# A change to a kernel

A Trainium2 kernel in raw Bass. Each change is traced through the code before it is run; then its result is given, and at the end why.

## The inputs

From the reference program:

~~~python
kernel_name = 'mk_flamingo_gated_d2_seqx_r2_3e72f8'
~~~

The reference program's inputs, by name, type and shape:

~~~text
x: float32 [2, 2048, 512]
ctx_1024: float32 [2, 154, 512]
mask_BxSxS2_ik0: int32 [2, 2048, 154]
g_xattn: float32 [2]
g_ffn: float32 [2]
L0_xattn_wq_w: float32 [512, 512]
L0_xattn_wk_w: float32 [512, 512]
L0_xattn_wv_w: float32 [512, 512]
L0_xattn_dense_w: float32 [512, 512]
L0_xattn_wq_b: float32 [512]
L0_xattn_wk_b: float32 [512]
L0_xattn_wv_b: float32 [512]
L0_xattn_dense_b: float32 [512]
L0_ffn_W1: float32 [512, 2048]
L0_ffn_b1: float32 [2048]
L0_ffn_W2: float32 [2048, 512]
L0_ffn_b2: float32 [512]
L1_xattn_Wq: float32 [512, 512]
L1_xattn_bq: float32 [512]
L1_xattn_Wk: float32 [512, 512]
L1_xattn_bk: float32 [512]
L1_xattn_Wv: float32 [512, 512]
L1_xattn_bv: float32 [512]
L1_xattn_qn_scale: float32 [512]
L1_xattn_qn_bias: float32 [512]
L1_xattn_kn_scale: float32 [512]
L1_xattn_kn_bias: float32 [512]
L1_xattn_vn_scale: float32 [512]
L1_xattn_vn_bias: float32 [512]
L1_xattn_Wo: float32 [512, 512]
L1_xattn_bo: float32 [512]
L1_ffn_w1: float32 [512, 2048]
L1_ffn_b1: float32 [2048]
L1_ffn_w2: float32 [2048, 512]
L1_ffn_b2: float32 [512]
~~~

## The kernel

This version passes the check below. Parts that the changes do not touch are left out, as marked.

~~~python
import concourse.bass as bass
from concourse import mybir
from concourse.alu_op_type import AluOpType as ALU
from contextlib import ExitStack
from dataclasses import dataclass
import math
import numpy as np
DT = mybir.dt
F32, F32R, BF16, F16, I32 = DT.float32, DT.float32r, DT.bfloat16, DT.float16, DT.int32
ACT = mybir.ActivationFunctionType
AX = mybir.AxisListType
B, S, D = 2, 2048, 512
# ... lines 13 to 15 left out
KT = D // P
# ... lines 17 to 21 left out
NCH = B * CPB
# ... lines 23 to 58 left out
class Named:
# ... lines 60 to 65 left out
    def sb(self, name, shape, dt=F32):
        return self.ctx.enter_context(self.nc.sbuf_tensor(f"{self.prefix}_{name}", shape, dt))
    def ps(self, name, shape, dt=F32):
        return self.ctx.enter_context(self.nc.psum_tensor(f"{self.prefix}_{name}", shape, dt))
# ... lines 70 to 102 left out
class Front:
    def __init__(self, nc, ctx, pre, w, given):
        n, place = Named(nc, ctx, pre + "front"), Place(nc, pre + "front")
        self.nc, self.given = nc, given
        self.src = dict(ctx0=w["ctxT"][0], ctx1=w["ctxT"][1], wk=w["wk"], wv=w["wv"], wq=w["wq"], wd=w["wd"])
        base = dict(ctx=MIDDLE + 13 * T2, wk=KEYS_AT, wv=LAST, wq=0, wd=LAST)
# ... lines 109 to 112 left out
        self.parts = dict(ctx0=[(0, half)], ctx1=[(half, 2 * half)], wk=[(0, half), (half, 2 * half)],
                          wv=[(0, 2 * half)], wq=[(0, 2 * half)], wd=[(0, 2 * half)])
        self.order = ("wq", "wk", "ctx0", "ctx1", "wv", "wd") if given else \
            ("ctx0", "wk", "ctx1", "wv", "wq", "wd")
        self.loaded = {x: n.sem(f"{x}_in") for x in self.order}
        self.s_hi, self.s_lo = n.sem("s_hi"), n.sem("s_lo")
# ... lines 119 to 121 left out
    def after(self, name, half=-1):
        ahead = sum(len(self.parts[x]) for x in self.order[:self.order.index(name)])
        return ahead + (len(self.parts[name]) if half < 0 else half + 1)
# ... lines 125 to 133 left out
    def take_lo(self, dve, name):
        x = name.rstrip("01")
        for i, (a, b) in enumerate(self.parts[name]):
            dve.wait_ge(self.s_hi, self.after(name, i))
            self.nc.vector.tensor_tensor(self.lo[x][:, a:b], self.raw[x][:, a:b],
                                         self.hi[x][:, a:b].bitcast(F32), ALU.subtract).then_inc(self.s_lo, 1)
def layer_phase(nc, pre, w, ident, ident_bf, gate, gate_f, norm, place, x_in, front, ahead, src,
                mid, dst):
    with ExitStack() as ctx:
        n = Named(nc, ctx, pre + "lay")
        at = place.at
        keys = Keys(at("k_hi", KEYS_AT, [P, B, KT, KPAD], F32R),
                    at("k_lo", KEYS_AT + 5120, [P, B, KT, KPAD], F32R),
                    at("k_bd", BD_AT, [P, B, KT, GH, KEYS], F32R),
                    at("k_tail", KEYS_AT + 10240, [P, B, KT, SLOT]),
                    at("v_main", KEYS_AT + 18432, [P, B, D]),
                    at("v_tail", KEYS_AT + 22528, [P, B, KT, P]))
        ctx_v, wk_s, wv_s, wq, wd = (front.pair(x) for x in ("ctx", "wk", "wv", "wq", "wd"))
        ctx_v = [x[:, :].rearrange("p (b k c) -> p b k c", b=B, k=KT) for x in ctx_v]
        k_nat = at("k_nat", MIDDLE + 21 * T2, [P, 2 * B, D])
        v_nat = at("v_nat", LATE + 6 * T8, [P, B, D])
        kv_rows = at("kv_rows", LATE + 6 * T8 + 2 * T2, [P, 2, D])
        v_rows = at("v_rows", LATE + 3 * T8, [P, 2, D])
        k_all = at("k_all", LATE + 4 * T8, [P, B, KT, KPAD])
# ... lines 158 to 219 left out
        bank = [n.ps(f"bank{i}", [P, 512]) for i in range(2)]
# ... lines 221 to 224 left out
        s_lo = front.s_lo
# ... lines 226 to 237 left out
        xT_ps, xT_hi, xT_lo = n.sem("xT_ps"), n.sem("xT_hi"), n.sem("xT_lo")
# ... lines 239 to 250 left out
        cT_hi, cT_lo = n.sem("cT_hi"), n.sem("cT_lo")
# ... lines 252 to 266 left out
        given = front.given
        made = 1 if given else 0
# ... lines 269 to 282 left out
        def _(sp):
            def load(i):
                if i:
                    sp.wait_ge(xT_ps, KT * i)
                if i == last and given:
                    sp.wait_ge(front.stored, 16)
                if i == NCH + 1:
                    sp.wait_ge(stored, 16 * NCH)
                elif i >= NCH:
# ... lines 292 to 305 left out
            def load_residual(i):
                if i:
                    sp.wait_ge(stored, 16 * (i if i != NCH else last))
                else:
                    sp.wait_ge(v_placed, len(VT_RUNS) * B)
# ... lines 311 to 322 left out
            def weights(m):
                if m < 2:
                    sp.wait_ge(q_ps, KT * NCH)
                elif m < 10:
# ... lines 327 to 336 left out
            if not given:
                front.load(sp, "ctx0")
                front.load(sp, "wk")
                front.load(sp, "ctx1")
                load(0)
            sp.dma_start(kv_rows[:, 0, :], w["bk_rows"]).then_inc(k_rows_in, 16)
            front.load(sp, "wv")
            if not given:
                front.load(sp, "wq")
# ... lines 346 to 368 left out
            front.load(sp, "wd")
# ... lines 370 to 420 left out
        def _(pool):
# ... lines 422 to 481 left out
            if not given:
# ... lines 483 to 524 left out
        def _(act):
# ... lines 526 to 555 left out
            def v_tail_of(b):
                if norm:
                    act.wait_ge(v_ready, 2 * b + 2)
                else:
                    act.wait_ge(kv_bias, 4 + 2 * b + 2)
                for r, t, n in VT_RUNS:
                    a = P * t + DH * ((r - t) % GH)
                    if n == 1:
                        to = keys.v_tail[own_rows[r], b, t, a - P * t:a - P * t + DH]
                        v = v_nat[own_rows[r], b, a:a + DH]
                    else:
                        to, v = (x.rearrange("p (n c) -> p n c", n=n)[:, :, 0:DH] for x in (
                            keys.v_tail[own_rows[r], b].rearrange("p t c -> p (t c)")[:, a:a + (P - DH) * n],
                            v_nat[own_rows[r], b, a:a + (P - DH) * n]))
                    nc.scalar.activation(to, v, ACT.Copy).then_inc(v_placed, 1)
            def xT_front(i, ks):
                if i > NCH:
                    act.wait_ge(h_ps, MT * (i - NCH))
                for k in ks:
                    act.wait_ge(xT_ps, KT * i + k + 1)
                    nc.scalar.activation((xT if i < NCH else xTf)[0][:, k, :],
                                         (bank if i <= NCH else tr)[k % 2][:, :], ACT.Copy)\
                        .then_inc(xT_hi, 1)
# ... lines 579 to 609 left out
            def c_evict(it, t):
                act.wait_ge(c_ps, KT * it + t + 1)
                if it >= 2:
                    act.wait_ge(cT_lo, KT * (it - 2) + t + 1)
                nc.scalar.activation(c_sb[:, it % 2, t, :], values[:, :], ACT.Copy).then_inc(c_out, 1)
            def s_evict(it):
# ... lines 616 to 618 left out
                else:
                    act.wait_ge(k_lo, B)
                    act.wait_ge(bd_done, 2 * GH * B)
                nc.scalar.activation(s_sb[:, :], sums[:, :], ACT.Copy).then_inc(s_out, 1)
            def cT_back(it, ts):
                for t in ts:
                    act.wait_ge(c_normed, KT * it + t + 1)
                    nc.scalar.activation(cT[0][:, t, :], c_sb[:, it % 2, t, :], ACT.Copy)\
                        .then_inc(cT_hi, 1)
            def weights_hi(m):
                for i, ready in enumerate((w1_in, w2_in)):
                    act.wait_ge(ready[m % WB], 16 * (m // WB + 1))
                    nc.scalar.activation(tw_hi[m][:, i, :], tw_raw[m][:, i, :], ACT.Copy)\
                        .then_inc(w_hi, 1)
            def relu_hi(u):
                act.wait_ge(h_ps, u + 1)
                if u >= 2:
                    act.wait_ge(h_lo, u - 1)
                nc.scalar.activation(full[u % 2][:, :], hid[u % 2][:, :], ACT.Relu,
                                     bias=b1[:, u % MT:u % MT + 1]).then_inc(h_full, 1)
                act.wait_ge(h_full, u + 1)
                if u >= HB:
                    act.wait_ge(h_used, u - HB + 1)
                nc.scalar.activation(h[0][u % HB][:, :], full[u % 2][:, :], ACT.Copy)\
                    .then_inc(h_hi, 1)
            def gelu_ends(u):
                act.wait_ge(h_full, u + 1)
                if u >= 2:
                    act.wait_ge(dist, u - 1)
                nc.scalar.activation(grid[u % 2][:, :], full[u % 2][:, :], ACT.Identity,
                                     bias=grid_bias[:, 2:3]).then_inc(gridded, 1)
                act.wait_ge(gridded, u + 1)
                if u >= 2:
                    act.wait_ge(added, u - 1)
                if u >= AB:
                    act.wait_ge(h_lo, u - AB + 1)
                nc.scalar.activation(at_grid[u % AB][:, :], grid[u % 2][:, :], ACT.Gelu,
                                     bias=grid_bias[:, 0:1]).then_inc(ends, 1)
                nc.scalar.activation(at_next[u % 2][:, :], grid[u % 2][:, :], ACT.Gelu,
                                     bias=grid_bias[:, 1:2]).then_inc(ends, 1)
            def rounded_hi(u):
                act.wait_ge(added, u + 1)
                nc.scalar.activation(at_grid[u % AB][:, :], at_grid[u % AB][:, :], ACT.Identity,
                                     bias=grid_bias[:, 3:4]).then_inc(rounded, 1)
                act.wait_ge(rounded, u + 1)
                if u >= HB:
# ... lines 665 to 673 stand in the diff
            k_out_of(0)
            k_out_of(1)
            k_bd_of(0, (0, 1))
            if not norm:
                q_front(0, (2,))
            k_bd_of(0, (2, 3))
            if not norm:
                q_front(0, (3,))
            k_hi_of(0)
            if norm:
                act.wait_ge(zeroed, n_zero)
                q_front_norm(0, range(KT))
            k_hi_of(1)
            k_bd_of(1, range(GH))
            act.wait_ge(pick_done, 2)
            for it in range(NCH):
                more = it < last
                xT_front(it + 1, (0, 1))
# ... lines 692 to 699 stand in the diff
                    else:
                        relu_hi(0)
                exps_main(it, 0)
                if not norm:
                    if more:
                        q_front(it + 1, (1,))
                    else:
                        relu_hi(1)
                exps_main(it, 1)
                c_evict(it, 0)
                if more and not norm:
                    q_front(it + 1, (2, 3))
                exps_main(it, 2)
                c_evict(it, 1)
                exps_main(it, 3)
                if it:
# ... lines 716 to 731 stand in the diff
                    weights_hi(1)
            if norm:
                gelu_ends(0)
                gelu_ends(1)
            weights_hi(2)
            weights_hi(3)
            if norm:
                rounded_hi(0)
                rounded_hi(1)
            cT_back(last, range(KT))
            for m in range(2, MT):
                for mm in ((4, 5, 6) if m == 2 else (m + 4,)):
                    if mm < MT:
                        weights_hi(mm)
                if m == MT - 1:
                    xT_front(NCH + 1, (0, 1))
                if norm:
                    gelu_ends(m)
                else:
                    relu_hi(m)
                if m == MT - 1:
                    xT_front(NCH + 1, (2, 3))
                if norm and m > 2:
                    rounded_hi(m - 1)
            for f in range(1, NCH):
                for m in range(MT):
                    u = MT * f + m
                    turn = m == MT - 1 and f < last
                    if turn:
                        xT_front(NCH + f + 1, (0, 1))
                    if norm:
                        gelu_ends(u)
                    else:
                        relu_hi(u)
                    if turn:
                        xT_front(NCH + f + 1, (2, 3))
                    if norm:
                        rounded_hi(u - 1)
                    if ahead and f == last and m in (8, 10, 15):
                        for name in {8: ("wq",), 10: ("wk",), 15: ("ctx0", "ctx1")}[m]:
                            ahead.round_hi(act, name)
            if norm:
                rounded_hi(MT * NCH - 1)
# ... lines 775 to 782 left out
        def _(dve):
# ... lines 784 to 811 left out
            def xT_front(i, ks=range(KT)):
                to, ps = (xT if i < NCH else xTf), (bank if i <= NCH else tr)
                for k in ks:
                    dve.wait_ge(xT_hi, KT * i + k + 1)
                    nc.vector.tensor_tensor(to[1][:, k, :], ps[k % 2][:, :],
                                            to[0][:, k, :].bitcast(F32), ALU.subtract)\
                        .then_inc(xT_lo, 1)
# ... lines 819 to 866 left out
            def lo_of(it, t):
                dve.wait_ge(cT_hi, KT * it + t + 1)
                nc.vector.tensor_tensor(cT[1][:, t, :], c_sb[:, it % 2, t, :],
                                        cT[0][:, t, :].bitcast(F32), ALU.subtract).then_inc(cT_lo, 1)
# ... lines 871 to 938 left out
                dve.wait_ge(h_used, MT * f + MT)
                if f:
                    dve.wait_ge(yf_done, QT * f)
                for q in range(QT):
                    nc.vector.tensor_tensor(y_at[:, q, :], score[:, q, :], out_bias[:, :], ALU.add)\
                        .then_inc(y_bias, 1)
            def y_rounded(f, q):
                dve.wait_ge(y_bias, QT * f + q + 1)
                nc.vector.tensor_scalar(y_at[:, q, :], y_at[:, q, :], ROUND_256, ROUND_256, ALU.add,
                                        ALU.subtract).then_inc(y_round, 1)
                dve.wait_ge(y_round, QT * f + q + 1)
                if q == 0:
                    dve.wait_ge(xg_loaded, 16 * (NCH + f))
                nc.vector.scalar_tensor_tensor(xg[:, q, :], y_at[:, q, :], gate_f, xg[:, q, :],
                                               ALU.mult, ALU.add).then_inc(yf_done, 1)
            def kv_evict(u):
                if u == 0:
                    dve.wait_ge(k_rows_in, 48 if norm else 16)
                if u == 4:
                    dve.wait_ge(v_rows_in, 16)
                dve.wait_ge(kv_ps, u + 1)
                nc.vector.tensor_tensor(kv_to(u), kv_bank(u), kv_rows[:, u // 4, :], ALU.add)\
                    .then_inc(kv_bias, 1)
                if norm:
                    dve.wait_ge(kv_bias, u + 1)
                    nc.vector.bn_stats(kv_stats[:, u, :], kv_to(u)).then_inc(kv_st, 1)
                    dve.wait_ge(kv_st, u + 1)
                    nc.vector.bn_aggr(kv_mv[:, u, :], kv_stats[:, u, :]).then_inc(kv_agg, 1)
            def k_normalise(u):
                dve.wait_ge(kv_rs, u + 1)
                nc.vector.tensor_scalar(k_nat[:, u, :], k_nat[:, u, :], kv_mv[:, u, 0:1],
                                        kv_rstd[:, u:u + 1], ALU.subtract, ALU.mult).then_inc(k_norm, 1)
            def v_normalise(i):
                u = 4 + i
                dve.wait_ge(kv_rs, u + 1)
                dve.wait_ge(v_norm_in, 32)
                nc.vector.scalar_tensor_tensor(kv_to(u), kv_to(u), kv_mv[:, u, 0:1], v_rows[:, 0, :],
                                               ALU.subtract, ALU.mult).then_inc(v_scaled, 1)
                dve.wait_ge(v_scaled, i + 1)
                nc.vector.scalar_tensor_tensor(kv_to(u), kv_to(u), kv_rstd[:, u:u + 1], v_rows[:, 1, :],
                                               ALU.mult, ALU.add).then_inc(v_ready, 1)
            def k_lo_of(b):
                dve.wait_ge(k_hi, b + 1)
# ... lines 982 to 987 stand in the diff
                kv_evict(2)
                kv_evict(3)
            else:
                for name in ("ctx0", "wk", "ctx1"):
                    front.take_lo(dve, name)
                norm_stats(0)
                front.take_lo(dve, "wv")
                kv_evict(0)
                norm_apply(0)
                kv_evict(1)
# ... lines 998 to 1004 stand in the diff
                    k_normalise(u)
                mask_front(0)
                maskT_front(0, 0)
                maskT_front(0, 1)
                q_rows_front(0, (0, 1))
                norm_stats(1)
                q_rows_front(0, (2, 3))
                q_norm_stats(0)
                norm_apply(1)
                q_norm_apply(0)
                maskT_front(0, 2)
                kv_evict(4)
                maskT_front(0, 3)
                kv_evict(5)
                qT_front(0, range(KT))
            else:
                q_front(0, (0, 1))
                norm_stats(1)
                q_front(0, (2,))
                norm_apply(1)
                q_front(0, (3,))
            dve.wait_ge(kv_zeroed, 2)
            dve.wait_ge(ones_set, 1)
            for m in range(NM):
                max_of(0, m)
                if not norm:
                    if m in (4, 8, 12, 15):
                        kv_evict({4: 4, 8: 5, 12: 6, 15: 7}[m])
                    if m == 2:
                        k_lo_of(0)
                else:
                    if m == 1:
                        k_lo_of(0)
                    if m == 2:
                        maskT_front(0, 4)
                    if m in (4, 6):
                        v_normalise(m // 2 - 2)
                    if m in (8, 15):
                        kv_evict(6 + m // 15)
            for it in range(last):
                xT_front(it + 1)
                if it:
                    recip_of(it - 1)
                else:
                    k_lo_of(1)
                for half in ((0, 1), (2, 3)):
                    if norm:
                        q_rows_front(it + 1, half)
                    else:
                        q_front(it + 1, half)
                    if not norm and half[0] == 0:
                        norm_stats(it + 2)
                if norm:
                    q_norm_stats(it + 1)
                    norm_stats(it + 2)
                    q_norm_apply(it + 1)
                else:
# ... lines 1062 to 1070 stand in the diff
                    norm_apply(it + 2)
# ... lines 1072 to 1079 stand in the diff
                        qT_front(it + 1, (m,))
                    if m in (4, 6, 10, 13) and norm:
                        maskT_front(it + 1, {4: 1, 6: 2, 10: 3, 13: 4}[m])
                    if it and m in (7, 11, 14):
# ... lines 1084 to 1089 stand in the diff
                if norm:
                    round_hidden(u)
                else:
                    relu_lo(u)
            c_back(last - 1, (0, 1))
            c_back(last - 1, (2, 3))
            y_back(last - 1, 0)
            recip_of(last)
            if norm:
                gelu(0)
            y_back(last - 1, 1)
            if norm:
                gelu(1)
            y_back(last - 1, 2)
            if norm:
                rounded_lo(0)
            y_back(last - 1, 3)
            if norm:
                rounded_lo(1)
            c_back(last, (0, 1))
            c_back(last, (2, 3))
            for q in range(QT):
                weights_lo_late(2 + q)
                y_back(last, q)
            for u in range(2, MT * NCH):
                f, m = u // MT, u % MT
                turn = m == MT - 1 and f < last
                if norm:
                    if f and m == 0:
                        gelu_parts(u - 1)
                        rounded_lo(u - 2)
                        gelu_sum(u - 1)
                    if f and m == 1:
                        rounded_lo(u - 2)
                    round_hidden(u)
                    if u >= 4 and not (f and m < 2):
                        rounded_lo(u - 2)
                    if turn:
                        xT_front(NCH + f + 1, (0, 1))
                    if u >= 3 and not (f and m == 0):
                        gelu(u - 1)
                    if turn:
                        xT_front(NCH + f + 1, (2, 3))
                    if f and m == 1:
# ... lines 1134 to 1136 left out
                else:
                    if turn:
                        xT_front(NCH + f + 1, (0, 1))
                    relu_lo(u)
                    if turn:
                        xT_front(NCH + f + 1, (2, 3))
# ... lines 1143 to 1151 left out
                if ahead and f == last and m in (8, 11, 15):
                    for name in {8: ("wq",), 11: ("wk",), 15: ("ctx0", "ctx1")}[m]:
                        ahead.take_lo(dve, name)
# ... lines 1155 to 1173 left out
        def _(pe):
            q_free = q_filled if norm else q_lo
            def xT_front(i, ks):
                if i >= made:
                    pe.wait_ge(x_norm, QT * (i - made) + QT)
                to = bank if i <= NCH else tr
                for k in ks:
                    if k >= 2:
                        pe.wait_ge(xT_lo, KT * i + k - 1)
                    elif i == NCH + 1:
                        if k:
                            pe.wait_ge(recip_done, NCH)
                        else:
                            pe.wait_ge(c_out, KT * NCH)
                    elif i > NCH:
                        pe.wait_ge(xT_lo, KT * i + k - 1)
                    elif i >= 3:
                        pe.wait_ge(y_done, QT * (i - 3) + 3 + k)
                    elif i:
                        pe.wait_ge(q_free, KT * (i - 1) + 3 + k)
                        if i == 1:
                            pe.wait_ge(kv_bias, 7 + k)
                    for q in range(QT):
                        done = nc.tensor.transpose(to[k % 2][:, q * P:(q + 1) * P],
                                                   x_in[:, q, k * P:(k + 1) * P], ident[:, :])
                    done.then_inc(xT_ps, 1)
            def kv_part(u, k):
                b, side = u % 4 // 2, u % 2
                if u == 0 and k in (0, 2):
                    pe.wait_ge(s_lo, max(front.after("wk", k // 2), front.after("ctx0")))
                elif u in (2, 4) and k == 0:
                    pe.wait_ge(s_lo, front.after("ctx1" if u == 2 else "wv"))
                if u in (4, 5) and k == 0:
                    pe.wait_ge(k_out, 2 * u - 2)
                elif u > 5 and k == 0:
                    pe.wait_ge(q_free, u - 3)
                lhs = [x[:, b, k, side * P:(side + 1) * P] for x in ctx_v]
                rhs = [x[:, k * D:(k + 1) * D] for x in (wk_s if u < 4 else wv_s)]
                done = hi_lo_matmul(nc, kv_bank(u), lhs, rhs, k == 0, k == KT - 1)
                if k == KT - 1:
                    done.then_inc(kv_ps, 1)
            def kT_front(b):
                if norm:
                    pe.wait_ge(k_norm, 2 * b + 2)
                pe.wait_ge(kv_bias, 4)
                for t in range(KT):
                    to, at = kT_bank(b, t), (t % 2) * 256
                    nc.tensor.transpose(to[:, at:at + P], k_nat[:, 2 * b, t * P:(t + 1) * P], ident[:, :])
                    nc.tensor.transpose(to[:, at + P:at + KPAD],
                                        k_nat[0:SLOT, 2 * b + 1, t * P:(t + 1) * P],
                                        ident[0:SLOT, 0:SLOT]).then_inc(kT_ps, 1)
# ... lines 1225 to 1235 stand in the diff
                        else:
                            lhs = [x[:, k * D + t * P:k * D + (t + 1) * P] for x in wq]
                            rhs = [x[:, k, :] for x in xT]
                        done = hi_lo_matmul(nc, bank[t % 2][:, :], lhs, rhs, k == 0, k == KT - 1)
                    done.then_inc(q_ps, 1)
            def qT_front(it, ts):
                pe.wait_ge(q_norm, QT * it + QT)
                for t in ts:
                    if t >= 2:
                        pe.wait_ge(q_filled, KT * it + t - 1)
                    if it >= 2:
                        pe.wait_ge(c_normed, KT * (it - 2) + t + 1)
                    for q in range(QT):
                        done = nc.tensor.transpose(bank[t % 2][:, q * P:(q + 1) * P],
                                                   qn[:, q, t * P:(t + 1) * P], ident[:, :])
                    done.then_inc(qT_ps, 1)
            def max_of(it, m):
                t, q, b = m // QT, m % QT, it // CPB
                if m == 0 and norm:
                    pe.wait_ge(mask_done, it + 1)
                if q == 0:
                    pe.wait_ge(q_hi, KT * it + t + 1)
                if m >= 2:
                    pe.wait_ge(max_done, NM * it + m - 1)
                elif it:
                    pe.wait_ge(exp_done, NS * it)
                elif m:
                    pe.wait_ge(k_out, KT)
                if m == 0 and it % CPB == 0:
                    pe.wait_ge(bd_done, 2 * GH * (b + 1))
                for a in range(2):
                    to = score[:, 2 * (m % 2) + a, 0:2 * KEYS].rearrange("p (h k) -> p h k", h=2)
                    if norm:
                        nc.tensor.matmul(to, ident_bf[:, :], mask_add[:, q, :].unsqueeze(1)
                                         .broadcast_to([P, 2, KEYS]), start=True, stop=False)
                    done = nc.tensor.matmul(to, qT_of(it)[0][:, t, q * P:(q + 1) * P],
                                            keys.bd[:, b, t, 2 * a:2 * a + 2, :],
                                            start=not norm, stop=True)
                done.then_inc(max_ps, 1)
            def neg_front(it):
                pe.wait_ge(max_done, NM * it + NM)
                if it:
                    pe.wait_ge(s_out, it)
# ... lines 1279 to 1303 left out
            def scores_tail_max(it):
                pe.wait_ge(neg_done, it + 1)
                if it == 0:
                    pe.wait_ge(pick_done, 2)
                for t in range(KT):
                    for j in range(GH):
                        done = nc.tensor.matmul(score[slot(t, j), t, :], pick[own_rows[j], KT + t, slot(t, j)].bitcast(F32),
                                                negT[own_rows[j], :].bitcast(F32), start=False, stop=True,
                                                skip_group_check=True)
                    done.then_inc(score_ps, 1)
# ... lines 1314 to 1335 left out
            def values_of(it, t):
                b = it // CPB
                pe.wait_ge(exp_done, NS * it + KT + GH * (t + 1))
                if KT * it + t:
                    pe.wait_ge(c_out, KT * it + t)
                else:
                    pe.wait_ge(kv_bias, 8)
                if t == 0 and it % CPB == 0:
                    pe.wait_ge(v_placed, len(VT_RUNS) * (b + 1))
                for j in range(GH):
                    own = slice(DH * j, DH * (j + 1))
                    nc.tensor.matmul(values[own, :], keys.v_tail[:, b, t, own], p_tail[:, t, :],
                                     start=True, stop=False, skip_group_check=True)
                for j in range(GH):
                    head = GH * t + j
                    done = nc.tensor.matmul(values[DH * j:DH * (j + 1), :],
                                            keys.v_main[:, b, DH * head:DH * (head + 1)],
                                            p_main[:, t % 2, j, :], start=False, stop=True,
                                            skip_group_check=True)
                done.then_inc(c_ps, 1)
                if t == 0 and it:
                    pe.wait_ge(recip_done, it)
                for j in range(GH):
                    done = nc.tensor.matmul(sums[DH * j:DH * (j + 1), :], e_main[:, t, :],
                                            p_main[:, t % 2, j, :], start=t == 0,
                                            stop=t == KT - 1, skip_group_check=True)
                if t == 0:
                    for g in range(KT):
                        done = nc.tensor.matmul(sums[DH * g:DH * (g + 1), :], e_tail[:, :],
                                                p_tail[:, g, :], start=False, stop=False,
                                                skip_group_check=True)
                done.then_inc(p_used, 1)
            def sums_front(it):
                pe.wait_ge(s_out, it + 1)
                if it < last:
                    pe.wait_ge(neg_done, it + 2)
                for q in range(QT):
                    done = nc.tensor.matmul(sums[:, q * HEADS:(q + 1) * HEADS],
                                            s_sb[:, q * P:(q + 1) * P], gather[:, :],
                                            start=True, stop=True)
                done.then_inc(sT_ps, 1)
            def recips(it, ts):
                for t in ts:
                    pe.wait_ge(widened, KT * it + t + 1)
                    if t < 2 and it == last - 1:
                        pe.wait_ge(h_full, t + 1)
                    elif t < 2 and it + 2 < NCH:
                        pe.wait_ge(q_row if norm else q_lo, KT * (it + 2) + t + 3)
                    elif t < 2:
                        pe.wait_ge(y_done, QT * (it - 1) + 3 + t)
                    elif norm and it + 2 < NCH:
                        pe.wait_ge(q_filled, KT * (it + 2) + t - 1)
                    else:
                        pe.wait_ge(c_normed, KT * it + t - 1)
                    for q in range(QT):
                        done = nc.tensor.transpose(bank[t % 2][:, q * P:(q + 1) * P],
                                                   r_wide[:, t % RB, q, :],
                                                   ident[:, :])
# ... lines 1394 to 1403 stand in the diff
                    pe.wait_ge(q_filled, KT * (it + 2) + q + 3)
                done = hi_lo_matmul(nc, bank[q % 2][:, :], [x[:, k, q * P:(q + 1) * P] for x in cT],
                                    [x[:, k * D:(k + 1) * D] for x in wd], k == 0, k == KT - 1)
                if k == KT - 1:
                    done.then_inc(y_ps, 1)
            def first_product(u):
                f, m = u // MT, u % MT
                if f == 0:
                    if m < 2:
                        pe.wait_ge(w_lo, 2 * m + 2)
                    else:
                        pe.wait_ge(w_lo_late, 2 * m - 2)
                if u == 0:
                    pe.wait_ge(xT_lo, KT * NCH + KT)
                if u in (2, 3):
                    pe.wait_ge(y_done, QT * last + u + 1)
                if u >= 2:
                    pe.wait_ge(h_full, u - 1)
                for k in range(KT):
                    if m == 0 and f:
                        pe.wait_ge(xT_lo, KT * (NCH + f) + k + 1)
                    done = hi_lo_matmul(nc, hid[u % 2][:, :],
                                        [x[m][:, 0, k * P:(k + 1) * P] for x in (tw_hi, tw_lo)],
                                        [x[:, k, :] for x in xTf], k == 0, k == KT - 1)
                done.then_inc(h_ps, 1)
            def second_product(u):
                f, m = u // MT, u % MT
                if u == 0:
                    pe.wait_ge(exp_done, NS * NCH)
                pe.wait_ge(h_lo, u + 1)
                for q in range(QT):
                    if m == 0 and f:
                        pe.wait_ge(y_bias if norm else yf_done, QT * (f - 1) + q + 1)
                    done = hi_lo_matmul(nc, score[:, q, :],
                                        [x[u % HB][:, q * P:(q + 1) * P] for x in h],
                                        [x[m][:, 1, :] for x in (tw_hi, tw_lo)], m == 0, m == MT - 1)
                    if u == MT * NCH - 1:
# ... lines 1441 to 1450 stand in the diff
            q_front(0, (2, 3))
            if norm:
                for u in (4, 5):
                    for k in range(KT):
                        kv_part(u, k)
                qT_front(0, range(KT))
            for m in range(NM):
                max_of(0, m)
                if not norm:
                    kv_part(4 + m // KT, m % KT)
                elif m % 2 == 0:
                    kv_part(6 + m // (2 * KT), m // 2 % KT)
            for it in range(NCH):
                more = it < last
                xT_front(it + 1, (0,))
# ... lines 1466 to 1473 stand in the diff
                    q_front(it + 1, (0,))
                else:
                    first_product(0)
                scores_main(it, 0)
                if more:
                    q_front(it + 1, (1,))
                else:
                    first_product(1)
                scores_main(it, 1)
                values_of(it, 0)
                if more:
                    q_front(it + 1, (2, 3))
                scores_main(it, 2)
                values_of(it, 1)
# ... lines 1488 to 1505 stand in the diff
                        y_back(it - 1, 14)
                        y_back(it - 1, 15)
            values_of(last, 3)
            for i in range(KT * QT):
                y_back(last - 1, i)
                if i == KT - 1:
                    sums_front(last)
            recips(last, (0, 1))
            second_product(0)
            recips(last, (2, 3))
            second_product(1)
            for i in range(KT * QT):
                y_back(last, i)
            for u in range(2, MT * NCH):
                f, m = u // MT, u % MT
                first_product(u)
                if f or m >= LAG + 2:
                    if m >= LAG:
                        second_product(u - LAG)
                    elif m < 2:
                        second_product(MT * f - 2 + m)
                if m == MT - 2 and f < last:
                    xT_front(NCH + f + 1, (0, 1))
                if m == MT - 1:
                    if f < last:
                        xT_front(NCH + f + 1, (2, 3))
                    second_product(MT * f + MT - 3)
            second_product(MT * NCH - 2)
            second_product(MT * NCH - 1)
def flamingo_kernel(nc, d, out):
    with ExitStack() as ctx:
        sb = lambda name, shape, dt=F32: ctx.enter_context(nc.sbuf_tensor(name, shape, dt))
        ident, ident_bf = sb("ident", [P, P]), sb("ident_bf", [P, P], BF16)
        gates = sb("gates", [P, 4])
        streams = [nc.dram_tensor(f"stream{i}", [B * S, D], F32).ap() for i in range(3)]
        constants_phase(nc, ident, ident_bf, gates, d["ident"], d["gates"])
        x_in = Place(nc, "both").at("x_in", LATE + 5 * T8, [P, QT, D])
        ws, fronts = [], []
        for layer in range(2):
            pre = f"l{layer}_"
            w = {k[3:]: v for k, v in d.items() if k.startswith(pre)}
            ws.append(w | {k: d[k] for k in ("ctxT", "pick", "e_main", "e_tail", "gather", "mask", "maskT")})
            fronts.append(Front(nc, ctx, pre, ws[layer], given=layer == 1))
# ... lines 1549 to 1556 left out
def kernel(**inputs):
# ... lines 1558 to 1563 left out
    d = {"x": a["x"].reshape(B * S, D), "ident": np.eye(P, dtype=f32)}
    d["gates"] = rows(np.concatenate([a["g_xattn"], a["g_ffn"]]))
    c = a["ctx_1024"].transpose(0, 2, 1)
    ctxT = np.zeros((B, D, 2 * P), f32)
# ... lines 1568 to 1597 left out
    for layer, names in enumerate((("wq_w", "wk_w", "wv_w", "dense_w", "wq_b", "wk_b", "wv_b", "dense_b"),
                                   ("Wq", "Wk", "Wv", "Wo", "bq", "bk", "bv", "bo"))):
        wq, wk, wv, wd, bq, bk, bv, bd = (a[f"L{layer}_xattn_{x}"] for x in names)
        if layer == 0:
            wq, wk, wv, wd = (np.ascontiguousarray(x.T) for x in (wq, wk, wv, wd))
        p = f"l{layer}_"
        d |= {p + "wq": wq, p + "wk": wk, p + "wv": wv, p + "wd": wd}
# ... lines 1605 to 1620 left out
    out = nc.dram_tensor("out", [B * S, D], F32, kind="ExternalOutput").ap()
    flamingo_kernel(nc, aps, out)
    r = run_bass_kernel_spmd(nc, [{f"in_{k}": np.ascontiguousarray(v) for k, v in d.items()}], core_ids=[0])
    return r.results[0]["out"].reshape(B, S, D)
~~~

## The check

Each version is built for the chip and then run in the instruction-level simulator with its race detector on. The run must end, and the outputs must be finite and agree with the reference within bounds. A version can fail by a data race, a semaphore race, a deadlock, NaN or inf, wrong values, a read of memory that it has not written, or a refusal by the build. The simulator fills memory that was never written with NaN and refuses most reads of bytes that still belong to an earlier tile.

## Change 1, to the kernel above

~~~diff
--- before.py
+++ after.py
@@ -665,9 +665,12 @@
                     act.wait_ge(h_used, u - HB + 1)
                 nc.scalar.activation(h[0][u % HB][:, :], at_grid[u % AB][:, :], ACT.Identity,
                                      bias=grid_bias[:, 4:5]).then_inc(h_hi, 1)
+            if given:
+                xT_front(0, range(KT))
             for name in (("wv",) if given else ("ctx0", "wk", "ctx1", "wv", "wq")):
                 front.round_hi(act, name)
-            xT_front(0, range(KT))
+            if not given:
+                xT_front(0, range(KT))
             pick_front()
             if not norm:
                 q_front(0, (0, 1))
@@ -692,8 +695,8 @@
                 neg_front(it)
                 xT_front(it + 1, (2, 3))
                 exps_tail(it)
-                if it == 0:
-                    v_tail_of(0)
+                if it < B:
+                    v_tail_of(it)
                 if not norm:
                     if more:
                         q_front(it + 1, (0,))
@@ -716,16 +719,16 @@
                     cT_back(it - 1, (0, 1))
                 else:
                     front.round_hi(act, "wd")
+                c_evict(it, 2)
                 if more and norm:
                     q_front_norm(it + 1, (0, 1))
-                c_evict(it, 2)
+                    c_evict(it, 3)
                 if it:
                     cT_back(it - 1, (2, 3))
-                else:
-                    v_tail_of(1)
-                c_evict(it, 3)
                 if more and norm:
                     q_front_norm(it + 1, (2, 3))
+                else:
+                    c_evict(it, 3)
                 s_evict(it)
                 if it == last - 1:
                     weights_hi(0)
@@ -982,6 +985,7 @@
                 nc.vector.tensor_tensor(keys.lo[:, b, :, :], k_all[:, b, :, :],
                                         keys.hi[:, b, :, :].bitcast(F32), ALU.subtract).then_inc(k_lo, 1)
             if given:
+                xT_front(0)
                 kv_evict(0)
                 kv_evict(1)
                 front.take_lo(dve, "wv")
@@ -998,7 +1002,7 @@
                 kv_evict(2)
                 front.take_lo(dve, "wq")
                 kv_evict(3)
-            xT_front(0)
+                xT_front(0)
             dve.wait_ge(consts_in, n_consts)
             if norm:
                 for u in range(4):
@@ -1062,9 +1066,6 @@
                     norm_apply(it + 2)
                 if it:
                     c_back(it - 1, (0, 1))
-                elif norm:
-                    v_normalise(2)
-                    v_normalise(3)
                 if norm:
                     mask_front(it + 1)
                     maskT_front(it + 1, 0)
@@ -1072,8 +1073,6 @@
                     qT_front(it + 1, (0, 1))
                 if it:
                     c_back(it - 1, (2, 3))
-                else:
-                    front.take_lo(dve, "wd")
                 for m in range(NM):
                     max_of(it + 1, m)
                     if m in (2, 3) and norm:
@@ -1084,6 +1083,11 @@
                         y_back(it - 1, (m - 6) // 4)
                 if it:
                     y_back(it - 1, 3)
+                else:
+                    if norm:
+                        v_normalise(2)
+                        v_normalise(3)
+                    front.take_lo(dve, "wd")
             xT_front(NCH)
             recip_of(last - 1)
             for u in range(2):
@@ -1225,11 +1229,12 @@
             def q_front(it, ts):
                 if it == 0:
                     pe.wait_ge(s_lo, front.after("wq"))
-                pe.wait_ge(xT_lo, KT * it + KT)
                 for t in ts:
                     if t >= 2:
                         pe.wait_ge(q_row if norm else q_lo, KT * it + t - 1)
                     for k in range(KT):
+                        if t == 0:
+                            pe.wait_ge(xT_lo, KT * it + k + 1)
                         if norm:
                             lhs = [x[:, k, t * P:(t + 1) * P] for x in xT]
                             rhs = [x[:, k * D:(k + 1) * D] for x in wq]
@@ -1394,10 +1399,10 @@
                     done.then_inc(rT_ps, 1)
             def y_back(it, i):
                 q, k = i // KT, i % KT
-                if i == 0:
-                    pe.wait_ge(cT_lo, KT * it + KT)
-                    if it == 0:
-                        pe.wait_ge(s_lo, front.after("wd"))
+                if q == 0:
+                    pe.wait_ge(cT_lo, KT * it + k + 1)
+                if i == 0 and it == 0:
+                    pe.wait_ge(s_lo, front.after("wd"))
                 if k == 0 and q >= 2:
                     pe.wait_ge(y_done, QT * it + q - 1)
                 elif k == 0 and norm and it + 2 < NCH:
@@ -1441,10 +1446,15 @@
                         done.then_inc(h_row, 1)
                 if u < MT * NCH - 1:
                     done.then_inc(h_used, 1)
+            if given:
+                xT_front(0, (0, 1))
             for u in range(4):
                 for k in range(KT):
                     kv_part(u, k)
-            xT_front(0, range(KT))
+                if given and u == 0:
+                    xT_front(0, (2, 3))
+            if not given:
+                xT_front(0, range(KT))
             q_front(0, (0, 1))
             for b in range(B):
                 kT_front(b)
@@ -1466,8 +1476,8 @@
                 neg_front(it)
                 xT_front(it + 1, (1,))
                 scores_tail(it)
+                scores_tail_max(it)
                 xT_front(it + 1, (2, 3))
-                scores_tail_max(it)
                 if it:
                     sums_front(it - 1)
                 if more:
@@ -1488,18 +1498,20 @@
                 scores_main(it, 3)
                 if it:
                     recips(it - 1, (0, 1))
+                values_of(it, 2)
                 if more and norm:
                     qT_front(it + 1, (0, 1))
-                values_of(it, 2)
+                    values_of(it, 3)
                 if it:
                     recips(it - 1, (2, 3))
                 if more:
                     for m in range(NM):
                         max_of(it + 1, m)
                         if m == 1:
-                            values_of(it, 3)
                             if norm:
                                 qT_front(it + 1, (2, 3))
+                            else:
+                                values_of(it, 3)
                         if it and m >= 2:
                             y_back(it - 1, m - 2)
                     if it:
~~~

### Trace

1. The hunks in order.
- ACT prologue: for `given`, `xT_front(0)` moves ahead of `front.round_hi(act, "wv")` (xT[0], `bank[0..1]`, xT_hi).
- ACT loop: `v_tail_of(1)` moves from late in it=0 to it=1, after `exps_tail(1)` (keys.v_tail, v_nat, v_placed). `c_evict(it, 2)` and `c_evict(it, 3)` are reordered around `q_front_norm`.
- DVE prologue: for `given`, `xT_front(0)` comes first; otherwise its place is unchanged.
- DVE loop: `v_normalise(2)`, `v_normalise(3)` and `take_lo(dve, "wd")` move to the end of it=0.
- PE `q_front`: one wait on xT_lo `KT * it + KT` becomes `KT * it + k + 1`, only at t == 0.
- PE `y_back`: the wait on cT_lo `KT * it + KT` becomes `k + 1`, for q == 0.
- PE prologue: for `given`, xT_front(0) is split around kv_part(0).
- PE loop: `scores_tail_max` moves before `xT_front(it + 1, (2, 3))`; `values_of(it, 2)` and `values_of(it, 3)` move around qT_front.

2. Prologue for `given`. PE issues transposes k=0,1, then kv_part(0), then k=2,3. For k=2 it waits xT_lo ≥ 1, which needs DVE `xT_front(0)` and ACT `xT_front(0)`. Both now stand first in their prologues, so neither waits on kv_evict. kv_part(0) waits only on s_lo counts for wk and ctx0, and these are produced by `ahead` in the previous layer. No cycle appears. Do kv_bank(0..3) share `bank`? That helper is left out. The waits `kv_bias, 7 + k` at i == 1 and `q_free, u - 3` for u > 5 suggest that only units 6 and 7 use it. No fault follows from the printed lines. The placement of xT against staging buffers is left out too.

3. v_tail_of(1). At it=1 and norm it waits v_ready ≥ 4. DVE gives that at the end of it=0, after max_of(1, 0..15). Those need PE max_of(1, m), which follows values_of(0, 2) and, for norm, values_of(0, 3). These need c_evict(0, 0..2), which ACT issues in it=0 with no wait for v_ready ≥ 4. PE first needs v_placed for b=1 when `it % CPB == 0`, at it=4. SP `load_residual(0)` also waits for v_placed `len(VT_RUNS) * B`, and its place among the other loads is left out. A mask load queued behind it would matter for mask_front(1), but no printed line shows that. This stays unresolved, with no failure shown.

4. Order of values_of and c_evict. For norm with `more`, PE runs values 2, qT(0,1), values 3, recips(2,3); ACT runs c_evict 2, q_front_norm(0,1), c_evict 3, cT_back. values_of(it, 3) waits c_out `KT * it + 3`, satisfied by c_evict 2. In non-norm trips, values_of(it, 3) follows max_of m=1 and ACT reaches c_evict 3 by the `else`. On the last trip PE issues `values_of(last, 3)` after the loop and ACT again takes the `else`. Counts agree.

5. scores_tail_max before transposes 2,3. It waits neg_done ≥ it + 1. ACT calls neg_front(it) after xT_front(it+1, (0, 1)) and before (2, 3), so it does not depend on the moved transposes. ACT's exps_tail still follows. This is only an earlier issue of the same instructions.

6. q_front, by hand, it=0 in the non-given layer. PE runs `xT_front(0, range(KT))`. Transpose k goes to `to[k % 2]`, and `to = bank`:
- k=0 → bank[0], k=1 → bank[1].
- k=2 → bank[0], after xT_lo ≥ 1 (`KT * i + k - 1`).
- k=3 → bank[1], after xT_lo ≥ 2.

So when the transposes have been issued, xT_lo is known to be at least 2. The data of k=2 is in bank[0]. ACT reads it under xT_ps ≥ 3, then DVE reads it under xT_hi ≥ 3 and increments xT_lo to 3.

7. Then `q_front(0, (0, 1))`, t=0: output `bank[t % 2]` = bank[0], `start` true at k == 0. The old wait was xT_lo ≥ 4, which covered the consumption of k=2. What now covers it before the k=0 product? `pe.wait_ge(xT_lo, KT * it + k + 1)` asks for 1 there, already passed. k=1 asks for 2, also passed. Only k=2 asks for 3, after two products have already been written into bank[0]. The s_lo wait for wq does not help: DVE does `front.take_lo(dve, "wq")` before `xT_front(0)`, so that count says nothing of k=2's eviction.

8. Does something else hold it in a steady trip? For it=1, making chunk 2: PE transposes k=2 with xT_lo ≥ 9 and k=3 with xT_lo ≥ 10, then `sums_front(0)` (s_out ≥ 1, neg_done ≥ 2), then `q_front(2, (0,))`. Its first wait is xT_lo ≥ 9. The bank[0] eviction of k=2 is xT_lo = 11. neg_done ≥ 2 comes from a step ACT serves before xT_front(2, (2, 3)). The intervening waits therefore do not imply 11. Chunks up to the last repeat the pattern. PE in-order issue orders the transpose with the matmul, but not the ACT and DVE reads with the matmul. PSUM guidance in the Trainium skill says that two engines on the same bank and quadrant at once are a collision and need a semaphore guard. Here the ACT Copy and DVE subtract read all of bank[0] while PE overwrites it.

9. y_back has the same shape. recips(it, (2, 3)) puts t=2 in bank[0]. y_back(it, 0) writes bank[0] at k=0 under cT_lo ≥ `KT * it + 1`, where it was `KT * it + 4`. The full count implied the c_back read of t=2. For norm with `it + 2 < NCH`, a q_filled wait remains. For y_back(last, 0), second_product(1) waits h_lo ≥ 2. DVE's u=0,1 work comes before c_back(last, ...), so that gives no cover. Part of the k == 0 branch is left out, so this is a second, less certain, exposure.

10. v_nat, v_rows and raw wd live longer in DVE it=0. PE reads of wd's low part wait on s_lo `front.after("wd")`, which remains. What reuses v_rows' bytes is left out.

11. Weighing. The unordered overwrite of bank[0] by q_front's t=0 product against the reads of transpose k=2 exists at the first chunk and at later ones, on printed lines alone. All semaphore counts can still be reached, so no hang is shown. Wrong numbers could follow, but the race detector should meet the unordered accesses first. The forecast is a data race in PSUM.

Verdict before the run: it fails with a data race (chance of passing: 5 in 100).

### Result

The version failed with a data race.

~~~text
PsumBankConflict: PSUM bank conflict (core 0): Activation READ(l0_lay_bank0) and the earlier PE WRITE(l0_lay_bank0) both use PSUM bank 0, partitions 0-31, and nothing orders them: the earlier instruction is PE instruction #66 and engine Activation is only synchronized with PE instructions through #60.
Prior Instruction I-3609 :  PE Matmult out=[dt.float32@l0_lay_bank0_set:[[512, 128], [1, 512]]] in=[dt.float32r@l0_at_xT_lo_set:[[2048, 128], [1, 512]], dt.float32r@l0_front_wq_hi_set:[[2048, 128], [1, 128]]] start_tensor_calc=False stop_tensor_calc=False tile_size=(128, 128) tile_position=(0, 0) 
Current Instruction I-511 : ACT Activation wait:S[l0_lay_xT_ps]>=3 out=[dt.float32r@l0_at_xT_hi_set+1024:[[2048, 128], [1, 512]]] in=[dt.float32@l0_lay_bank0_set:[[512, 128], [1, 512]], 0, 1, 0] func=ActivationFunctionType.Copy  update:S[l0_lay_xT_hi]++1
~~~

## Trying a fix

Steps 6 to 8 found it: PE's Matmult writes `l0_lay_bank0` while the Activation waiting on xT_ps >= 3 still reads transpose 2. A repair owes count 3 before product 0 of t == 0; step 9's cT_lo wait in `y_back` needs the same floor.

~~~diff
--- before.py
+++ after.py
@@ -1235,5 +1235,5 @@
                     for k in range(KT):
                         if t == 0:
-                            pe.wait_ge(xT_lo, KT * it + k + 1)
+                            pe.wait_ge(xT_lo, KT * it + max(k + 1, 3))
                         if norm:
                             lhs = [x[:, k, t * P:(t + 1) * P] for x in xT]
@@ -1401,5 +1401,5 @@
                 q, k = i // KT, i % KT
                 if q == 0:
-                    pe.wait_ge(cT_lo, KT * it + k + 1)
+                    pe.wait_ge(cT_lo, KT * it + max(k + 1, 3))
                 if i == 0 and it == 0:
                     pe.wait_ge(s_lo, front.after("wd"))
~~~

Count 3 follows both reads of transpose 2 in bank[0], and count 4 at k == 3 precedes t == 1 in bank[1]; `y_back` gains the same order. No wait exceeds its former KT * it + KT, so these lines add no cycle. What remains is left-out code: buffer placement behind the earlier xT_front(0), and loads queued behind v_placed. Those make a second fault possible, but a pass is more likely. Chance of passing: 80 in 100.

The patched version passed the check.

The pass confirms that a floor of 3 in `q_front` closes the reported race and shows no second fault in the simulator; the patched version was not run on a chip. It cures the fault and keeps the finer waits for k=2 and k=3, giving up only the start of the k=0 and k=1 products before count 3. The `y_back` hunk was not tested alone. The forecast's doubts about placement and loads rested on left-out code.

## Why change 1 failed

The deciding rule is in the PSUM page of the Trainium skill: two engines may not use one bank and quadrant at once unordered. Before the change, the wait for `KT * it + KT` protected the output bank as well as the operand, because it covered the last DVE read, which itself follows ACT's. The page measures such collisions as an error with wrong reads, and PE could also overwrite unread data, so on a chip the values could be wrong or the run could end with a collision error.

The trace in hindsight. Steps 6 and 7 decided it, and they hold. The counts in steps 6 to 8 recompute. Step 9 is false in saying that part of the k == 0 branch is left out: with the diff the branch is printed whole, and its q_filled wait does not apply to `y_back(last, 0)`. The `y_back` exposure itself is likely, but the body of `c_back` is left out and no message names it; the patched version closes it with a floor of 3. Step 2 guessed at `kv_bank`, step 3 rested on left-out loads and an unprinted `CPB` for "at it=4", and step 10 rested on left-out placements. The patched version keeps those moves and passed, which settles these doubts for the simulator.

To carry over. When one full-count wait is split into per-slice waits, check what else the full count protected: here the output bank of the first product still held an unread later slice, so k=0 needed the count of the last reader of that bank as well as of its own operand.
